# Pre-norm transformer block with causal grouped-query attention and gated feed-forward

A Trainium2 kernel in Tile, and a series of changes to it. Each change is traced through the code, then its result is given.

The kernel works through 32 groups (batch, query block `m`, half `hf`), four heads each, in four slots of eight groups. For group g + 2 TensorE writes plain scores into the PSUM tiles `pairs`, VectorE reduces them to negated row maxima in `low`, and a trip through DRAM puts these into spare rows of `qa`, so that `less_score` for group g yields scores with the maximum already subtracted. ScalarE takes exponentials, GPSIMD zeroes the above-diagonal part, and `averages` multiplies by values that carry columns of ones for the sums. Projections, output products and feed-forward of other batches are queued as steps with costs, which `fill` traces in the gaps between attention instructions. Dependencies follow the order in which the Python code traces the instructions, so a read must be traced after the write it needs.

## The inputs

The reference program's inputs, by name, type and shape:

~~~text
L0_attn_resid: float32 [4, 512, 512]
L0_attn_Wq: float32 [512, 512]
L0_attn_Wk: float32 [512, 128]
L0_attn_Wv: float32 [512, 128]
L0_attn_Wo: float32 [512, 512]
L0_ffn_W_gate: float32 [1376, 512]
L0_ffn_W_up: float32 [1376, 512]
L0_ffn_W_down: float32 [512, 1376]
~~~

## The kernel

This version passes the check below.

~~~python
import math
from collections import deque
from contextlib import ExitStack
import numpy as np
import concourse.bass as bass
import concourse.tile as tile
from concourse import mybir
from concourse.bass import ts
from concourse.masks import make_identity
from concourse._compat import with_exitstack
F32 = mybir.dt.float32
AF = mybir.ActivationFunctionType
ALU = mybir.AluOpType
PSUM = bass.MemoryType.PSUM
B, T, D = 4, 512, 512
NH, NKV, DH = 32, 8, 16
FF = 1376
P = 128
NT = T // P
NK = D // P
NF = (FF + P - 1) // P
EPS = 1e-5
MASKED = -1e30
BIG = 3.0e38
HEAD_ROWS = np.array(
    [
        (4 * (4 * t + r) + 2 * u + hf) * DH + d
        for t in range(2)
        for u in range(2)
        for r in range(4)
        for hf in range(2)
        for d in range(DH)
    ]
)
KEY_ROWS = np.array([(4 * t + r) * DH + d for r in range(4) for t in range(2) for d in range(DH)])
ROTATE = [16 * hf + (d + 8) % 16 for hf in range(2) for d in range(DH)]
SWAP = [(d + 16) % 32 for d in range(32)]
GROUPS = [(b, m, hf) for b in range(B) for m in range(4) for hf in range(2)]
def rope_table():
    f = np.float32
    idx = np.arange(0, DH, 2, dtype=f) / f(DH)
    freq = f(1.0 / (2.0 * math.pi)) * np.power(f(500000.0), -idx)
    factor, lo, hi, length = f(32.0), f(1.0), f(4.0), f(1024.0)
    scaled = np.where(freq < lo / length, freq / factor, freq)
    smooth = np.clip((length * freq - lo) / (hi - lo), f(0.0), f(1.0))
    mixed = (f(1.0) - smooth) * (freq / factor) + smooth * freq
    freq = np.where((freq >= lo / length) & (freq <= hi / length), mixed, scaled).astype(f)
    phase = f(2.0 * math.pi) * np.arange(T, dtype=f)[None, :] * freq[:, None]
    cos, sin = np.cos(phase), np.sin(phase)
    row = np.arange(P)
    d = row % DH
    sign = np.where(d < DH // 2, -1.0, 1.0).astype(f)[:, None]
    first = (row % 32 < DH).astype(f)[:, None]
    ones = [(row % 32 == at).astype(f)[:, None] for at in (16, 0)]
    return np.concatenate([cos[d % 8], sin[d % 8] * sign, first, f(1.0) - first, *ones], axis=1).astype(f)
@with_exitstack
def preln_block_kernel(
    ctx: ExitStack,
    tc: tile.TileContext,
    x: bass.AP,
    wq: bass.AP,
    wk: bass.AP,
    wv: bass.AP,
    wo: bass.AP,
    wg: bass.AP,
    wu: bass.AP,
    wd: bass.AP,
    rope: bass.AP,
    out: bass.AP,
):
    nc = tc.nc
    const = ctx.enter_context(tc.tile_pool(name="const", bufs=1))
    work = ctx.enter_context(tc.tile_pool(name="work", bufs=1))
    small = ctx.enter_context(tc.tile_pool(name="small", bufs=4))
    ps_sc = ctx.enter_context(tc.tile_pool(name="ps_sc", bufs=1, space=PSUM))
    ps_av = ctx.enter_context(tc.tile_pool(name="ps_av", bufs=1, space=PSUM))
    ps_mm = ctx.enter_context(tc.tile_pool(name="ps_mm", bufs=3, space=PSUM))
    dram = ctx.enter_context(tc.tile_pool(name="dram", bufs=1, space=bass.MemoryType.DRAM))
    ctx.enter_context(tc.manual_schedule())
    ident = const.tile([P, P], F32, name="ident")
    make_identity(nc, ident)
    neghalf = const.tile([P, 1], F32, name="neghalf")
    nc.gpsimd.memset(neghalf, -0.5)
    mask = const.tile([P, T], F32, name="mask")
    nc.gpsimd.memset(mask, 0.0)
    nc.gpsimd.affine_select(
        out=mask[:, T - P :],
        in_=mask[:, T - P :],
        compare_op=ALU.is_ge,
        fill=MASKED,
        base=0,
        pattern=[[-1, P]],
        channel_multiplier=1,
    )
    shared = const.tile([P, 3, 2, NK, P], F32, name="shared")
    flat = shared.rearrange("p a b k m -> p (a b k m)")
    wq_sb = flat[:, : NK * D].rearrange("p (k m) -> p k m", k=NK)
    wk_sb, wv_sb = shared[:, 2, 0, :, :], shared[:, 2, 1, :, :]
    wo_sb = const.tile([P, NK, D], F32, name="wo_sb")
    wd_sb = const.tile([P, NF, D], F32, name="wd_sb")
    rope_sb = const.tile([P, 2 * T + 4], F32, name="rope_sb")
    cos, sin = rope_sb[:, 0:T], rope_sb[:, T : 2 * T]
    first, second, one16, one0 = (rope_sb[:, 2 * T + n : 2 * T + n + 1] for n in range(4))
    halves = (first, second)
    low = [const.tile([P, 32], F32, name=f"low{n}") for n in range(3)]
    lowest = [dram.tile([P, 32], F32, name=f"lowest{n}") for n in range(2)]
    homes = [const.tile([P, NF, T], F32, name=f"home{n}") for n in range(3)] + [wd_sb]
    spill = dram.tile([P, NF, T], F32, name="spill")
    def values(n):
        return homes[n][:, 8:11, :].rearrange("p a c -> p (a c)").rearrange("p (j g d) -> p j g d", j=NT, g=NKV)
    cx = [const.tile([P, T], F32, name=f"cx{m}") for m in range(4)]
    e0 = const.tile([P, 4, T], F32, name="e0")
    e1 = const.tile([P, 4, T], F32, name="e1")
    e2 = const.tile([P, 4, 2 * P], F32, name="e2")
    xnTs = [const.tile([P, NK, T], F32, name=f"xnT{n}") for n in range(2)]
    xnT_of = {0: xnTs[0], 1: homes[3][:, :NK, :], 2: xnTs[0], 3: xnTs[1]}
    flip = [dram.tile([D, T], F32, name=f"flip{n}") for n in range(2)]
    pairs = [ps_sc.tile([P, 2, T], F32, name=f"sc{n}") for n in range(2)]
    plain, less = pairs
    av = ps_av.tile([P, T], F32, name="av")
    def load_w(t, src):
        nc.sync.dma_start(out=t, in_=src.rearrange("(k p) m -> p k m", p=P))
    full = deque()
    thin = [True]
    def emptied(n):
        for _ in range(n):
            for _, step in full.popleft():
                step()
    def bank():
        emptied(max(len(full) - 1, 0))
        return ps_mm.tile([P, T], F32, tag="mm", name="mm")
    xr = {}
    def load_xr(b, i):
        t = work.tile([P, D], F32, tag="xr", name="xr", bufs=6)
        nc.sync.dma_start(out=t, in_=x[b, ts(i, P), :])
        xr[b, i] = t
    def statistics(src):
        st = small.tile([P, 6], F32, tag="st", name="st")
        mv = small.tile([P, 2], F32, tag="mv", name="mv")
        rstd = small.tile([P, 1], F32, tag="rstd", name="rstd")
        nc.vector.bn_stats(st, src)
        nc.vector.bn_aggr(mv, st)
        nc.vector.tensor_scalar(rstd, mv[:, 1:2], EPS, None, ALU.add)
        nc.gpsimd.tensor_tensor(rstd, rstd, neghalf, ALU.pow)
        return src, mv, rstd
    def normalised(dst, found, by_act=False):
        src, mv, rstd = found
        if by_act:
            shift = mv[:, 1:2]
            nc.vector.tensor_scalar(shift, mv[:, 0:1], rstd, -1.0, ALU.mult, ALU.mult)
            nc.scalar.activation(dst, src, AF.Identity, bias=shift, scale=rstd)
        else:
            nc.vector.tensor_scalar(dst, src, mv[:, 0:1], rstd, ALU.subtract, ALU.mult)
    aside, later, later_act = deque(), deque(), deque()
    soon = deque()
    def do(queue, n=1):
        for _ in range(min(n, len(queue))):
            queue.popleft()[1]()
    def odd_steps(us, banks=True):
        for n in range(len(soon)):
            left, step = soon.popleft()
            if left > 0:
                soon.append((left - 1, step))
            else:
                aside.appendleft(step)
        while True:
            queue = (unread and later) or aside or (banks and full and full[0]) or later
            if not queue:
                return
            us -= queue[0][0]
            if us < -0.15:
                return
            do(queue)
            if full and not full[0]:
                full.popleft()
    narrow = [False]
    def product_of(out, lhsT, rhs, start, stop):
        if not narrow[0]:
            nc.tensor.matmul(out, lhsT=lhsT, rhs=rhs, start=start, stop=stop)
            return
        for c in range(0, out.shape[0], 32):
            nc.tensor.matmul(out[c : c + 32], lhsT=lhsT[:, c : c + 32], rhs=rhs, start=start, stop=stop)
    def transposed(xn, i, xnT):
        pt = bank()
        for k in range(NK):
            nc.tensor.transpose(pt[:, ts(k, P)], xn[:, ts(k, P)], ident)
        src = pt.rearrange("p (k q) -> p k q", k=NK)
        if i % 2 and not thin[0]:
            nc.vector.tensor_copy(xnT[:, :, ts(i, P)], src)
        else:
            nc.scalar.copy(xnT[:, :, ts(i, P)], src)
    def flipped(xn, i, n, dst, last=NT - 1):
        t = work.tile([P, D], F32, tag="g", name="xt", bufs=2)
        nc.vector.transpose(t, xn)
        turned = flip[n].rearrange("(c d) (i r s) -> i r d c s", d=32, r=4, s=32)
        for r in range(4):
            rows = t[32 * r : 32 * r + 32, :]
            nc.sync.dma_start(out=turned[i, r], in_=rows.rearrange("d (c s) -> d c s", s=32))
        for a in [i - 1, i] if i == last else [i - 1] if i > 0 else []:
            nc.sync.dma_start(out=dst[:, :, ts(a, P)], in_=flip[n].rearrange("(k p) t -> p k t", p=P)[:, :, ts(a, P)])
    def portions(products, finish, n=2):
        made = {}
        def part(a):
            if a == 0:
                made["ps"] = bank()
            for step in products[len(products) * a // n : len(products) * (a + 1) // n]:
                step(made["ps"])
            if a == n - 1:
                full.append(deque(finish(made["ps"])))
                if not thin[0]:
                    emptied(len(full))
        return [lambda a=a: part(a) for a in range(n)]
    def projected(w, m, xnT, finish):
        def product(ps, k, at):
            product_of(ps[:, at], w[:, k, ts(m, P)], xnT[:, k, at], k == 0, k == NK - 1)
        steps = [lambda ps, k=k, h=h: product(ps, k, ts(h, 2 * P)) for h in range(2) for k in range(NK)]
        return [(0.43, step) for step in portions(steps, finish, 8)]
    held = deque()
    holding = [False]
    def release():
        holding[0] = False
        while held:
            held.popleft()()
    def rotated(ps, dst, engine=nc.gpsimd):
        rot = work.tile([P, T], F32, tag="rot", name="rot", bufs=4)
        def put(step):
            held.append(step) if holding[0] and engine is nc.gpsimd else step()
        def sines():
            nc.vector.stream_shuffle(rot, ps, ROTATE)
            put(lambda: engine.tensor_tensor(rot, rot, sin, ALU.mult))
        def cosines():
            nc.vector.tensor_tensor(dst, ps, cos, ALU.mult)
            put(lambda: engine.tensor_tensor(dst, dst, rot, ALU.add))
        return [(0.73, sines), (0.69, cosines)]
    def both_steps(measure, norm, flip, tiles=range(NT), norm_us=0.6, flip_us=0.75):
        for i in tiles:
            yield 1.05, lambda i=i: measure(i)
            for a in [i - 1, i] if i == NT - 1 else [i - 1] if i > 0 else []:
                yield norm_us, lambda a=a: norm(a)
                yield flip_us, lambda a=a: flip(a)
    def both_steps_apart(measure, norm, flip, flip_us):
        steps = {"m": (1.05, measure), "n": (0.2, norm), "f": (flip_us, flip)}
        for kind, i in ("m0", "m1", "n0", "m2", "f0", "n1", "m3", "f1", "n2", "n3", "f2", "f3"):
            cost, step = steps[kind]
            yield cost, lambda step=step, i=int(i): step(i)
    def projections(b, n, early=False):
        home, xa, found, xn, ready = homes[n], {}, {}, {}, []
        xnT = xnT_of[b]
        def load(i):
            if early:
                xa[i] = xr[b, i]
            else:
                xa[i] = work.tile([P, D], F32, tag="xa", name="xa", bufs=4)
                nc.sync.dma_start(out=xa[i], in_=x[b, ts(i, P), :])
        def measure(i):
            found[i] = statistics(xa[i])
        def norm(i):
            xn[i] = work.tile([P, D], F32, tag="xa", name="xa", bufs=4) if early else xa[i]
            normalised(xn[i], found[i], by_act=b > 1)
        def flip(i):
            if b % 2:
                flipped(xn[i], i, 1, xnT)
            ready.append(i)
        def keys():
            def finish(ps):
                kr = work.tile([P, T], F32, tag="rot", name="kr", bufs=4)
                def spread():
                    release()
                    ks = work.tile([P, T], F32, tag="rot", name="ks", bufs=4)
                    nc.vector.stream_shuffle(ks, kr, SWAP)
                    for t, hf, src in ((0, 0, kr), (1, 1, kr), (0, 1, ks), (1, 0, ks)):
                        nc.gpsimd.tensor_scalar(
                            home[:, 4 + 2 * t + hf, :], src, halves[hf], (one16, one0)[hf], ALU.mult, ALU.add
                        )
                last = spread if early else lambda: soon.append((1, (0.75, spread)))
                return [*rotated(ps, kr, nc.vector if early else nc.gpsimd), (0.0, last)]
            return projected(wk_sb, 0, xnT, finish)
        def vals():
            def product(ps, i, k):
                product_of(ps[:, ts(i, P)], xnT[:, k, ts(i, P)], wv_sb[:, k, :], k == 0, k == NK - 1)
            def finish(ps):
                def copy():
                    nc.scalar.copy(
                        values(n)[:, :, :, DH : 2 * DH].rearrange("p i g d -> p (i g) d"),
                        ps.rearrange("p (a d) -> p a d", d=DH),
                    )
                return [(0.0, copy)]
            steps = [lambda ps, i=i, k=k: product(ps, i, k) for i in range(NT) for k in range(NK)]
            return [(0.45, step) for step in portions(steps, finish, 8)]
        def queries(m):
            engine = nc.vector if early and m == 0 else nc.gpsimd
            return projected(wq_sb, m, xnT, lambda ps: rotated(ps, home[:, m, :], engine))
        def begin():
            for i in range(NT):
                load(i)
            if b > 1:
                aside.extend(both_steps_apart(measure, norm, flip, 0.75 if b % 2 else 0.0))
            else:
                aside.extend(both_steps(measure, norm, flip, flip_us=0.75 if b % 2 else 0.0))
        def tail(i):
            while i not in ready:
                do(aside)
            if b % 2 == 0:
                transposed(xn[i], i, xnT)
        turned = [(0.0 if b % 2 else 0.45, lambda i=i: tail(i)) for i in range(NT)]
        rest = [*keys(), *queries(0), *vals()]
        for m in range(1, 4):
            rest += queries(m)
        return (0.0, begin), turned, rest
    def attended(b, by_pe=()):
        found, xn, ready = {}, {}, []
        def measure(i):
            found[i] = statistics(xr[b, i])
        def norm(i):
            xn[i] = work.tile([P, D], F32, tag="xa", name="xn", bufs=4)
            normalised(xn[i], found[i])
        def flip(i):
            if i not in by_pe:
                flipped(xn[i], i, b % 2, xnTs[0], last=NT - 1 - len(by_pe))
            ready.append(i)
        def outp(i):
            def product(ps, m):
                do(later, len(later))
                product_of(ps, cx[m][:, ts(i, P)], wo_sb[:, m, :], m == 0, m == 3)
            def finish(ps):
                def add():
                    nc.vector.tensor_tensor(xr[b, i], ps, xr[b, i], ALU.add)
                    aside.extend(both_steps(measure, norm, flip, [i]))
                return [(0.69, add)]
            return [(1.72, step) for step in portions([lambda ps, m=m: product(ps, m) for m in range(4)], finish)]
        def tail():
            while NT - 1 not in ready:
                do(aside)
            for i in by_pe:
                transposed(xn[i], i, xnTs[0])
        def begin():
            if (b, 0) not in xr:
                for i in range(NT):
                    load_xr(b, i)
        first = [(0.0, begin), *(step for i in range(NT) for step in outp(i))]
        return first, [(0.45 * len(by_pe), tail)]
    wgu = {}
    def load_f(c):
        if c >= B * NF or c in wgu:
            return
        f = c % NF
        n = min(P, FF - f * P)
        t = shared[:, (c + 2) % 3, :, :, :]
        for a, w in enumerate((wg, wu)):
            load_w(t[:, a, :, :n], w[:, f * P : f * P + n])
        wgu[c] = t
    def hidden(b, n):
        gs = {}
        def half(f, a):
            c = b * NF + f
            m = min(P, FF - f * P)
            def product(ps, k):
                if a == 0 and k == 0:
                    load_f(c + 2)
                product_of(ps[:m, :], wgu[c][:, a, k, :m], xnTs[0][:, k, :], k == 0, k == NK - 1)
            def finish(ps):
                return [(0.69, lambda: gated(ps))]
            def gated(ps):
                if a == 0:
                    gs[f] = work.tile([P, T], F32, tag="g", name="g", bufs=2)
                    nc.scalar.activation(gs[f][:m, :], ps[:m, :], AF.Tanh, scale=0.5)
                    nc.vector.scalar_tensor_tensor(gs[f][:m, :], gs[f][:m, :], 1.0, ps[:m, :], ALU.add, ALU.mult)
                else:
                    nc.vector.tensor_tensor(homes[n][:m, f, :], ps[:m, :], gs[f][:m, :], ALU.mult)
            return [(1.72, step) for step in portions([lambda ps, k=k: product(ps, k) for k in range(NK)], finish)]
        return [step for f in range(NF) for a in range(2) for step in half(f, a)]
    def down(b, n, tiles=range(NT)):
        py = {}
        def part(i, lo, hi):
            if lo == 0:
                py[i] = bank()
            for f in range(lo, hi):
                m = min(P, FF - f * P)
                product_of(py[i], homes[n][:m, f, ts(i, P)], wd_sb[:m, f, :], f == 0, f == NF - 1)
            if hi == NF:
                nc.vector.scalar_tensor_tensor(xr[b, i], py[i], 0.5, xr[b, i], ALU.mult, ALU.add)
                nc.sync.dma_start(out=out[b, ts(i, P), :], in_=xr[b, i])
        for i in tiles:
            for lo, hi in ((0, 2), (2, 4), (4, 6), (6, 8), (8, NF)):
                yield 0.858 * (hi - lo), lambda i=i, lo=lo, hi=hi: part(i, lo, hi)
    qa = {}
    def masked(g):
        if g >= len(GROUPS):
            return
        b, m, hf = GROUPS[g]
        qa[g] = work.tile([P, T], F32, tag="qa", name="qa", bufs=3)
        nc.gpsimd.tensor_scalar(qa[g], homes[HOME[b]][:, m, :], halves[hf], 1.0, ALU.mult, ALU.mult)
    def keys_of(g):
        b, m, hf = GROUPS[g]
        return homes[HOME[b]][:, 4 + 2 * (m // 2) + hf, :]
    def rows_of(r):
        return slice(32 * r, 32 * r + 32)
    def plain_score(g, r, i, dst, halves=(64, 0)):
        n = P * (i + 1)
        for c in halves:
            q = P * i + c
            m = n if c or i == NT - 1 else n - 64
            nc.tensor.matmul(
                dst[c : c + 64, :m],
                lhsT=qa[g][rows_of(r), q : q + 64],
                rhs=keys_of(g)[rows_of(r), :m],
                start=True,
                stop=True,
            )
    def less_score(g, r, j, dst):
        for c in (0, 64):
            k, at = P * j + c, c if j else 0
            nc.tensor.matmul(
                dst[c : c + 64, at:],
                lhsT=keys_of(g)[rows_of(r), k : k + 64],
                rhs=qa[g][rows_of(r), P * j + at :],
                start=True,
                stop=True,
            )
    def both_scores(h, g, visit):
        for c, i, j, heads in visit:
            for r in heads:
                if h < len(GROUPS):
                    plain_score(h, r, i, plain[:, r % 2, c : c + P * (i + 1)])
                else:
                    less_score(g, r, j, plain[:, r % 2, c : c + T - P * j])
            for r in (2, 3) if heads[0] == 0 else (0, 1):
                less_score(g, r, j, less[:, r % 2, c : c + T - P * j])
    def greatest(g, r, i, src):
        n = P * (i + 1)
        junk = work.tile([P, T], F32, tag="junk", name="junk")
        nc.vector.tensor_tensor_reduce(
            out=junk[:, :n],
            in0=src,
            in1=mask[:, T - n :],
            scale=-1.0,
            scalar=BIG,
            op0=ALU.add,
            op1=ALU.min,
            accum_out=low[g % 3][:, NT * r + i : NT * r + i + 1],
        )
    def all_greatest(h, visit):
        if h < len(GROUPS):
            for c, i, j, heads in visit:
                for r in heads:
                    greatest(h, r, i, plain[:, r % 2, c : c + P * (i + 1)])
    def last_visit(h, g):
        for r in range(4):
            less_score(g, r, 2, pairs[r // 2][:, r % 2, : 2 * P])
        if h < len(GROUPS):
            for half in (64, 0):
                for r in range(4):
                    plain_score(h, r, 1, pairs[r // 2][:, r % 2, 2 * P :], (half,))
        for n in (0, 1):
            heads = slice(2 * n, 2 * n + 2)
            exponentials(e2[:, heads, :], pairs[n][:, :, : 2 * P])
            causal(e2, 0, heads)
        release()
        masked(g + 3)
        if h < len(GROUPS):
            for r in range(4):
                greatest(h, r, 1, pairs[r // 2][:, r % 2, 2 * P :])
    def turned_round(g):
        if g >= len(GROUPS):
            return
        t = small.tile([P, 32], F32, tag="turned", name="turned", bufs=2)
        nc.vector.transpose(t, low[g % 3])
        nc.sync.dma_start(out=lowest[g % 2], in_=t)
    def laid_out(g):
        if g >= len(GROUPS):
            return
        rows = qa[g].rearrange("(r s) (i a q) -> r s i a q", r=4, i=NT, a=4)[:, 16 * (1 - GROUPS[g][2])]
        src = lowest[g % 2].rearrange("(a u r i) q -> u i r a q", a=4, u=2, r=4)[0]
        for i in range(NT):
            nc.sync.dma_start(out=rows[:, i], in_=src[i])
    def exponentials(dst, src):
        nc.scalar.activation(dst, src, AF.Exp, scale=1.0 / math.sqrt(DH))
    def causal(e, c, heads=slice(0, 4)):
        nc.gpsimd.affine_select(
            out=e[:, heads, c : c + P],
            in_=e[:, heads, c : c + P],
            compare_op=ALU.is_ge,
            fill=0.0,
            base=0,
            pattern=[[0, heads.stop - heads.start], [1, P]],
            channel_multiplier=-1,
        )
    us = {}
    unread = []
    def averages(g):
        b, m, hf = GROUPS[g]
        v = values(HOME[b])
        while unread:
            do(later)
        for j, e, c in ((0, e0, 0), (1, e1, 0), (3, e1, 3 * P), (2, e2, 0)):
            n = T - P * j
            for r in range(4):
                nc.tensor.matmul(
                    av[32 * r : 32 * r + 32, P * j :],
                    lhsT=v[:, j, 4 * (m // 2) + r, DH * (1 - hf) : DH * (3 - hf)],
                    rhs=e[:, r, c : c + n],
                    start=j == 0,
                    stop=j == 2,
                )
        def low_half():
            us[m] = work.tile([P, T], F32, tag="us", name="us", bufs=2)
            nc.scalar.mul(cx[m], av, first)
            nc.scalar.mul(us[m], av, second)
        def high_half():
            nc.vector.scalar_tensor_tensor(cx[m], av, second, cx[m], ALU.mult, ALU.add)
        def high_sums():
            unread.clear()
            nc.vector.scalar_tensor_tensor(us[m], av, first, us[m], ALU.mult, ALU.add)
        def inverse():
            turned = work.tile([P, T], F32, tag="inv", name="inv", bufs=2)
            nc.vector.transpose(turned, us[m])
            us[m, "t"] = turned.rearrange("p (c h s) -> p c h s", h=2, s=DH)
            us[m, "r"] = small.tile([P, T // 32, 2], F32, tag="inverse", name="inverse", bufs=2)
            for h in range(2):
                nc.vector.reciprocal(us[m, "r"][:, :, h : h + 1], us[m, "t"][:, :, 1 - h, 0:1])
        def copies():
            nc.vector.tensor_copy(us[m, "t"], us[m, "r"].unsqueeze(3).broadcast_to([P, T // 32, 2, DH]))
        def scaled():
            nc.vector.transpose(us[m], us[m, "t"].rearrange("p c h s -> p (c h s)"))
            nc.gpsimd.tensor_tensor(cx[m], cx[m], us[m], ALU.mult)
        if hf == 0:
            later_act.append((0.0, low_half))
        else:
            unread.append(m)
            later.extend(((0.75, high_half), (0.75, high_sums), (1.1, inverse), (0.5, copies), (0.75, scaled)))
    HOME = {0: 0, 1: 1, 2: 2, 3: 1}
    def load_columns(t, src, lo, hi):
        nc.sync.dma_start(out=t[:, :, lo:hi], in_=src[:, lo:hi].rearrange("(k p) m -> p k m", p=P))
    for i in range(NT):
        load_xr(0, i)
    nc.gpsimd.memset(values(0), 1.0)
    for t in low:
        nc.gpsimd.memset(t, 0.0)
    load_w(wk_sb, wk)
    nc.sync.dma_start(out=rope_sb, in_=rope)
    load_columns(wq_sb, wq, 0, P)
    (begin1, turned1, rest1), (begin2, turned2, rest2), (begin3, turned3, rest3) = (
        projections(b, b) for b in range(1, B)
    )
    begin, turned, start = projections(0, 0, early=True)
    begin[1]()
    do(aside, len(aside))
    begin1[1]()
    load_w(wv_sb, wv)
    load_columns(wq_sb, wq, P, D)
    load_w(wo_sb, wo)
    thin[0] = False
    for cost, step in turned:
        step()
    for cost, step in start[:4]:
        step()
    do(aside, 6)
    for cost, step in start[4:16]:
        step()
    masked(0)
    masked(1)
    do(aside, 3)
    for cost, step in start[16:28]:
        step()
    low_heads, high_heads = (0, 1), (2, 3)
    visits = (
        ((0, 3, 0, low_heads),),
        ((0, 3, 0, high_heads),),
        ((0, 2, 1, low_heads), (3 * P, 0, 3, low_heads)),
        ((0, 2, 1, high_heads), (3 * P, 0, 3, high_heads)),
    )
    def fill(steps, upto, done):
        while steps and done + steps[0][0] / 2 <= upto:
            cost, step = steps.popleft()
            step()
            done += cost
            if not thin[0]:
                do(aside, 2)
        return done
    thin[0] = True
    opening = deque([*start[28:], *turned1, begin2, *rest1[:16]])
    each = sum(cost for cost, _ in opening) / 6
    done = 0.0
    for h in range(2):
        for n, entries in enumerate((((0, 3),), ((0, 2), (3 * P, 0)), ((0, 1),))):
            for c, i in entries:
                for r in range(4):
                    plain_score(h, r, i, pairs[r // 2][:, r % 2, c : c + P * (i + 1)])
            for r in range(4):
                for c, i in entries:
                    greatest(h, r, i, pairs[r // 2][:, r % 2, c : c + P * (i + 1)])
            if n == 2:
                turned_round(h)
            odd_steps((1.5, 1.0, 2.7 - h)[n])
            if h == 0:
                nc.gpsimd.memset(values(n + 1), 1.0)
            done = fill(opening, each * (3 * h + n + 1), done)
        if h == 0:
            laid_out(0)
            masked(2)
    for cost, step in opening:
        step()
    def slot(b, steps):
        steps = deque(steps)
        total = sum(cost for cost, _ in steps)
        done, part = 0.0, 0.0
        groups = range(8 * b, 8 * b + 8)
        thin[0] = b == 0
        narrow[0] = True
        def gap(n):
            nonlocal done, part
            part += total * ((0.2, 0.225, 0.2875, 0.2875) if thin[0] else (0.19, 0.19, 0.22, 0.22, 0.18))[n] / 8
            done = fill(steps, part, done)
        for g in groups:
            h = g + 2
            laid_out(g + 1)
            for n, visit in enumerate(visits):
                e = (e0, e0, e1, e1)[n]
                if h < len(GROUPS):
                    both_scores(h, g, visit)
                    exponentials(e[:, slice(0, 2) if n % 2 else slice(2, 4), :], less)
                elif n % 2 == 0:
                    both_scores(h, g, visit)
                    exponentials(e[:, 2:4, :], less)
                    exponentials(e[:, 0:2, :], plain)
                if n == 1:
                    causal(e0, 0)
                if n == 3:
                    causal(e1, 0)
                    causal(e1, 3 * P)
                all_greatest(h, visit)
                if n == 2:
                    do(later_act)
                holding[0] = n == 3
                odd_steps((1.3, 0.95, 0.95, 1.05)[n] if thin[0] else 2.3, n < 3)
                gap(n)
            last_visit(h, g)
            turned_round(h)
            averages(g)
            odd_steps(1.4)
            if not thin[0]:
                gap(4)
        thin[0] = narrow[0] = False
        emptied(len(full))
        if b == B - 1:
            do(later, len(later))
        for cost, step in steps:
            step()
    def after(step):
        return 0.0, step
    def woven(before, others, behind):
        return [*others[:4], *before, *others[4:-1], *behind, others[-1]]
    def spilled():
        nc.scalar.dma_start(out=spill, in_=homes[3])
    def load_down():
        whole = FF // P
        load_w(wd_sb[:, :whole, :], wd[: whole * P, :])
        nc.sync.dma_start(out=wd_sb[: FF - whole * P, whole, :], in_=wd[whole * P :, :])
    def restored():
        nc.scalar.dma_start(out=homes[1], in_=spill)
    turns = [step for pair in zip(turned2, *[iter(rest1[-8:])] * 2) for step in pair]
    slot(0, [*rest1[16:-8], *turns, begin3, *rest2, *turned3, *rest3[:-24]])
    before, behind = attended(0, by_pe=(2, 3))
    tiles = list(down(0, 0))
    cut = len(tiles) // 2
    layer = hidden(0, 0)
    slot(
        1,
        [
            before[0],
            *rest3[-24:-12],
            *before[1:],
            after(lambda: load_f(0)),
            *rest3[-12:-1],
            *behind,
            rest3[-1],
            after(lambda: load_f(1)),
            *layer[:4],
            after(spilled),
            *layer[4:20],
            after(load_down),
            *layer[20:],
            *tiles[:cut],
        ],
    )
    before, behind = attended(1)
    tiles, others = list(down(1, 0)), tiles[cut:]
    slot(2, [after(restored), *woven(before, others, behind), *hidden(1, 0), *tiles[:cut]])
    before, behind = attended(2)
    tiles, others = list(down(2, 2)), tiles[cut:]
    cut -= 4
    slot(3, [*woven(before, others, behind), *hidden(2, 2), *tiles[:cut]])
    before, behind = attended(3)
    for cost, step in [*woven(before, tiles[cut:], behind), *hidden(3, 0), *down(3, 0)]:
        step()
        do(aside, 2)
def kernel(**inputs):
    import concourse.bacc as _bacc
    from concourse.bass_utils import run_bass_kernel_spmd as _run
    a = {name: np.asarray(v) for name, v in inputs.items()}
    arrays = {
        "x": a["L0_attn_resid"],
        "wq": a["L0_attn_Wq"][:, HEAD_ROWS],
        "wk": a["L0_attn_Wk"][:, KEY_ROWS],
        "wv": a["L0_attn_Wv"],
        "wo": a["L0_attn_Wo"][HEAD_ROWS, :],
        "wg": a["L0_ffn_W_gate"].T,
        "wu": a["L0_ffn_W_up"].T,
        "wd": a["L0_ffn_W_down"].T,
        "rope": rope_table(),
    }
    nc = _bacc.Bacc("TRN2", target_bir_lowering=False, num_devices=1)
    sent, args = {}, []
    for name, v in arrays.items():
        v = np.ascontiguousarray(v)
        sent[f"in_{name}"] = v
        args.append(nc.dram_tensor(f"in_{name}", v.shape, mybir.dt.from_np(v.dtype), kind="ExternalInput").ap())
    args.append(nc.dram_tensor("out_0", (B, T, D), F32, kind="ExternalOutput").ap())
    with tile.TileContext(nc) as tc:
        preln_block_kernel(tc, *args)
    r = _run(nc, [sent], core_ids=[0])
    return r.results[0]["out_0"]
~~~

## The check

Each version is built for the chip and then run in the instruction-level simulator with its race detector on. The run must end, and the outputs must be finite and agree with the reference within bounds. A version can fail by a data race (a PSUM bank conflict among them), a semaphore race, a deadlock, NaN or inf, wrong values, a read of memory that it has not written, or a refusal by the build. The simulator fills memory that was never written with NaN and refuses most reads of bytes that still belong to an earlier tile. Tile gives a tile its slot at its first write; tiles of one tag take their slots in the order in which the code first writes them, while other ready work may be reordered; a deadlock over slots is found when the kernel is built.

## Change 1, to the kernel above

~~~diff
--- before.py
+++ after.py
@@ -215,22 +215,14 @@
             product_of(ps[:, at], w[:, k, ts(m, P)], xnT[:, k, at], k == 0, k == NK - 1)
         steps = [lambda ps, k=k, h=h: product(ps, k, ts(h, 2 * P)) for h in range(2) for k in range(NK)]
         return [(0.43, step) for step in portions(steps, finish, 8)]
-    held = deque()
-    holding = [False]
-    def release():
-        holding[0] = False
-        while held:
-            held.popleft()()
     def rotated(ps, dst, engine=nc.gpsimd):
         rot = work.tile([P, T], F32, tag="rot", name="rot", bufs=4)
-        def put(step):
-            held.append(step) if holding[0] and engine is nc.gpsimd else step()
         def sines():
             nc.vector.stream_shuffle(rot, ps, ROTATE)
-            put(lambda: engine.tensor_tensor(rot, rot, sin, ALU.mult))
+            engine.tensor_tensor(rot, rot, sin, ALU.mult)
         def cosines():
             nc.vector.tensor_tensor(dst, ps, cos, ALU.mult)
-            put(lambda: engine.tensor_tensor(dst, dst, rot, ALU.add))
+            engine.tensor_tensor(dst, dst, rot, ALU.add)
         return [(0.73, sines), (0.69, cosines)]
     def both_steps(measure, norm, flip, tiles=range(NT), norm_us=0.6, flip_us=0.75):
         for i in tiles:
@@ -265,7 +257,6 @@
             def finish(ps):
                 kr = work.tile([P, T], F32, tag="rot", name="kr", bufs=4)
                 def spread():
-                    release()
                     ks = work.tile([P, T], F32, tag="rot", name="ks", bufs=4)
                     nc.vector.stream_shuffle(ks, kr, SWAP)
                     for t, hf, src in ((0, 0, kr), (1, 1, kr), (0, 1, ks), (1, 0, ks)):
@@ -447,15 +438,13 @@
     def last_visit(h, g):
         for r in range(4):
             less_score(g, r, 2, pairs[r // 2][:, r % 2, : 2 * P])
-        if h < len(GROUPS):
-            for half in (64, 0):
-                for r in range(4):
-                    plain_score(h, r, 1, pairs[r // 2][:, r % 2, 2 * P :], (half,))
+        for r in range(4):
+            if h < len(GROUPS):
+                plain_score(h, r, 1, pairs[r // 2][:, r % 2, 2 * P :])
         for n in (0, 1):
             heads = slice(2 * n, 2 * n + 2)
             exponentials(e2[:, heads, :], pairs[n][:, :, : 2 * P])
             causal(e2, 0, heads)
-        release()
         masked(g + 3)
         if h < len(GROUPS):
             for r in range(4):
@@ -609,7 +598,7 @@
         narrow[0] = True
         def gap(n):
             nonlocal done, part
-            part += total * ((0.2, 0.225, 0.2875, 0.2875) if thin[0] else (0.19, 0.19, 0.22, 0.22, 0.18))[n] / 8
+            part += total * ((0.2, 0.225, 0.2875, 0.2875)[n] if thin[0] else 0.2) / 8
             done = fill(steps, part, done)
         for g in groups:
             h = g + 2
@@ -631,7 +620,6 @@
                 all_greatest(h, visit)
                 if n == 2:
                     do(later_act)
-                holding[0] = n == 3
                 odd_steps((1.3, 0.95, 0.95, 1.05)[n] if thin[0] else 2.3, n < 3)
                 gap(n)
             last_visit(h, g)
~~~

The change removes `held`, `holding` and `release`, issues the operations of `rotated` at once, scores both halves of a head together in `last_visit`, and gives five equal gap shares outside `thin`. Two things are to be checked: whether every write to `homes` is still traced before `masked` and `keys_of` read it, and whether `plain_score` fills the columns from `2 * P` before `greatest` reads them.

`cosines` now writes `dst` on VectorE and adds `rot` on `engine` in one call, so no row of `homes` stays half finished. `slot(0)` keeps its four shares. `rest1[:16]`, keys and first queries of batch 1, run in `opening`; its other query products end at cost 15.72 of 47.0, in group 2, and `masked(8)` comes at g = 5. Batch 2 ends inside `slot(0)`; `masked(16)` comes at g = 13. For batch 3, `spilled` follows `rest3[-1]`, and `restored` is the first step at g = 16, before `masked(24)` at g = 21. Each write is traced first.

In `last_visit`, i = 1 and n = 256. c = 64 fills 256 columns of rows 64–127, c = 0 fills 192 of rows 0–63. Rows 0–63, columns 448–511 keep older scores: the loop `for h in range(2)` wrote all 512 columns with i = 3, and the Trainium skill's page "PSUM — Partial Sum Buffer" says a first matmul clears bits, not data. `mask` adds -1e30 there, so `greatest` never selects them.

Verdict: it passes the check.

Result: the version passed the check.

## Change 2, on top of change 1

~~~diff
--- before.py
+++ after.py
@@ -386,28 +386,12 @@
         return homes[HOME[b]][:, 4 + 2 * (m // 2) + hf, :]
     def rows_of(r):
         return slice(32 * r, 32 * r + 32)
-    def plain_score(g, r, i, dst, halves=(64, 0)):
-        n = P * (i + 1)
-        for c in halves:
-            q = P * i + c
-            m = n if c or i == NT - 1 else n - 64
-            nc.tensor.matmul(
-                dst[c : c + 64, :m],
-                lhsT=qa[g][rows_of(r), q : q + 64],
-                rhs=keys_of(g)[rows_of(r), :m],
-                start=True,
-                stop=True,
-            )
+    def plain_score(g, r, i, dst):
+        k = keys_of(g)[rows_of(r), : P * (i + 1)]
+        nc.tensor.matmul(dst, lhsT=qa[g][rows_of(r), ts(i, P)], rhs=k, start=True, stop=True)
     def less_score(g, r, j, dst):
-        for c in (0, 64):
-            k, at = P * j + c, c if j else 0
-            nc.tensor.matmul(
-                dst[c : c + 64, at:],
-                lhsT=keys_of(g)[rows_of(r), k : k + 64],
-                rhs=qa[g][rows_of(r), P * j + at :],
-                start=True,
-                stop=True,
-            )
+        k = keys_of(g)[rows_of(r), ts(j, P)]
+        nc.tensor.matmul(dst, lhsT=k, rhs=qa[g][rows_of(r), P * j :], start=True, stop=True)
     def both_scores(h, g, visit):
         for c, i, j, heads in visit:
             for r in heads:
@@ -598,7 +582,7 @@
         narrow[0] = True
         def gap(n):
             nonlocal done, part
-            part += total * ((0.2, 0.225, 0.2875, 0.2875)[n] if thin[0] else 0.2) / 8
+            part += total * ((0.2, 0.225, 0.2875, 0.2875) if thin[0] else (0.19, 0.19, 0.22, 0.22, 0.18))[n] / 8
             done = fill(steps, part, done)
         for g in groups:
             h = g + 2
~~~

The change replaces the paired 64-row products in `plain_score` and `less_score` with one 128-row product each, and restores the uneven gap shares. Two things are to be checked: whether every caller's `dst` has exactly the width of the product written into it, and whether the above-diagonal scores now computed are excluded by `mask` in `greatest` and by `causal` before `averages` reads them.

`plain_score` multiplies against `P * (i + 1)` key columns. The loop `for h in range(2)` and `both_scores` pass `c : c + P * (i + 1)`; `last_visit` passes `2 * P :`, 256 columns for i = 1. `less_score` streams T - P * j query columns; its callers pass `c : c + T - P * j`, or `: 2 * P` for j = 2, again 256. The widest product has 512 fp32 columns, one 2 KiB bank, and each `pairs[n][:, a, :]` is one bank. Every destination is filled on all 128 rows.

In plain scores the new entries have column above row in the last P columns. `mask[:, T - n :]` holds -1e30 there, and `greatest` takes the minimum of negated sums, so 1e30 loses to the row's own diagonal. In `less_score` they have query below key. `causal` fills 0.0 exactly there: `e0` at 0, `e1` at 0 and `3 * P`, `e2` at 0, which are j = 0, 1, 3 and 2. Each call follows its `exponentials` and precedes `averages(g)`. The uneven shares again sum to 1.

Verdict: it passes the check.

Result: the version passed the check.

## Change 3, on top of change 1

This one passes the check and is taken as given; some later changes start from it.

~~~diff
--- before.py
+++ after.py
@@ -215,14 +215,22 @@
             product_of(ps[:, at], w[:, k, ts(m, P)], xnT[:, k, at], k == 0, k == NK - 1)
         steps = [lambda ps, k=k, h=h: product(ps, k, ts(h, 2 * P)) for h in range(2) for k in range(NK)]
         return [(0.43, step) for step in portions(steps, finish, 8)]
+    held = deque()
+    holding = [False]
+    def release():
+        holding[0] = False
+        while held:
+            held.popleft()()
     def rotated(ps, dst, engine=nc.gpsimd):
         rot = work.tile([P, T], F32, tag="rot", name="rot", bufs=4)
+        def put(step):
+            held.append(step) if holding[0] and engine is nc.gpsimd else step()
         def sines():
             nc.vector.stream_shuffle(rot, ps, ROTATE)
-            engine.tensor_tensor(rot, rot, sin, ALU.mult)
+            put(lambda: engine.tensor_tensor(rot, rot, sin, ALU.mult))
         def cosines():
             nc.vector.tensor_tensor(dst, ps, cos, ALU.mult)
-            engine.tensor_tensor(dst, dst, rot, ALU.add)
+            put(lambda: engine.tensor_tensor(dst, dst, rot, ALU.add))
         return [(0.73, sines), (0.69, cosines)]
     def both_steps(measure, norm, flip, tiles=range(NT), norm_us=0.6, flip_us=0.75):
         for i in tiles:
~~~

## Change 4, on top of change 3

~~~diff
--- before.py
+++ after.py
@@ -265,6 +265,7 @@
             def finish(ps):
                 kr = work.tile([P, T], F32, tag="rot", name="kr", bufs=4)
                 def spread():
+                    release()
                     ks = work.tile([P, T], F32, tag="rot", name="ks", bufs=4)
                     nc.vector.stream_shuffle(ks, kr, SWAP)
                     for t, hf, src in ((0, 0, kr), (1, 1, kr), (0, 1, ks), (1, 0, ks)):
@@ -394,9 +395,9 @@
         return homes[HOME[b]][:, 4 + 2 * (m // 2) + hf, :]
     def rows_of(r):
         return slice(32 * r, 32 * r + 32)
-    def plain_score(g, r, i, dst, halves=(64, 0)):
+    def plain_score(g, r, i, dst):
         n = P * (i + 1)
-        for c in halves:
+        for c in (64, 0):
             q = P * i + c
             m = n if c or i == NT - 1 else n - 64
             nc.tensor.matmul(
@@ -408,11 +409,11 @@
             )
     def less_score(g, r, j, dst):
         for c in (0, 64):
-            k, at = P * j + c, c if j else 0
+            k = P * j + c
             nc.tensor.matmul(
-                dst[c : c + 64, at:],
+                dst[c : c + 64, c:],
                 lhsT=keys_of(g)[rows_of(r), k : k + 64],
-                rhs=qa[g][rows_of(r), P * j + at :],
+                rhs=qa[g][rows_of(r), k:],
                 start=True,
                 stop=True,
             )
@@ -453,6 +454,7 @@
             heads = slice(2 * n, 2 * n + 2)
             exponentials(e2[:, heads, :], pairs[n][:, :, : 2 * P])
             causal(e2, 0, heads)
+        release()
         masked(g + 3)
         if h < len(GROUPS):
             for r in range(4):
@@ -606,7 +608,7 @@
         narrow[0] = True
         def gap(n):
             nonlocal done, part
-            part += total * ((0.2, 0.225, 0.2875, 0.2875)[n] if thin[0] else 0.2) / 8
+            part += total * ((0.2, 0.225, 0.2875, 0.2875) if thin[0] else (0.19, 0.19, 0.22, 0.22, 0.18))[n] / 8
             done = fill(steps, part, done)
         for g in groups:
             h = g + 2
@@ -628,6 +630,7 @@
                 all_greatest(h, visit)
                 if n == 2:
                     do(later_act)
+                holding[0] = n == 3
                 odd_steps((1.3, 0.95, 0.95, 1.05)[n] if thin[0] else 2.3, n < 3)
                 gap(n)
             last_visit(h, g)
~~~

The change restores the `release` calls, the setting of `holding` and the uneven gap shares, drops the `halves` parameter, and starts each `less_score` product at column `c` for every `j`. Two things are to be checked: whether the skipped block at `j == 0` holds written data that `causal` zeroes before `averages`, and whether `release` issues held additions before `spread` or `masked` reads their results.

At `j == 0` the c = 64 product now writes `dst[64:128, 64:]` and leaves rows 64–127, columns 0–63. Before any `less_score`, the loop `for h in range(2)` runs `plain_score` with i = 3 on four heads; its c = 64 product covers rows 64–127 and all 512 columns of both `pairs`. The Trainium skill's page "PSUM — Partial Sum Buffer" says a first matmul clears only bits and unwritten bytes keep readable data. `exponentials` thus reads old scores there. The block has query below key, so `causal(e0, 0)` at n = 1 fills it with 0.0 in all four heads, before `averages(g)`.

`put` appends only from `holding[0] = n == 3` until a `release`, and `last_visit` of the same group calls one. `masked(g + 3)` stands on the next line, so query rows are complete. `spread` calls `release` before shuffling `kr`. `spilled` also reads `homes[3]`: `rest3[-1]`, midpoint 24.77, falls into `gap(3)` of group 9, which reaches 27.19; `spilled`, at 31.86, falls into `gap(0)` of group 10, after the release.

Verdict: it passes the check.

Result: the version passed the check.

## Change 5, on top of change 3

~~~diff
--- before.py
+++ after.py
@@ -265,6 +265,7 @@
             def finish(ps):
                 kr = work.tile([P, T], F32, tag="rot", name="kr", bufs=4)
                 def spread():
+                    release()
                     ks = work.tile([P, T], F32, tag="rot", name="ks", bufs=4)
                     nc.vector.stream_shuffle(ks, kr, SWAP)
                     for t, hf, src in ((0, 0, kr), (1, 1, kr), (0, 1, ks), (1, 0, ks)):
@@ -394,11 +395,11 @@
         return homes[HOME[b]][:, 4 + 2 * (m // 2) + hf, :]
     def rows_of(r):
         return slice(32 * r, 32 * r + 32)
-    def plain_score(g, r, i, dst, halves=(64, 0)):
+    def plain_score(g, r, i, dst):
         n = P * (i + 1)
-        for c in halves:
+        for c in (64, 0):
             q = P * i + c
-            m = n if c or i == NT - 1 else n - 64
+            m = n if c else n - 64
             nc.tensor.matmul(
                 dst[c : c + 64, :m],
                 lhsT=qa[g][rows_of(r), q : q + 64],
@@ -408,11 +409,11 @@
             )
     def less_score(g, r, j, dst):
         for c in (0, 64):
-            k, at = P * j + c, c if j else 0
+            k = P * j + c
             nc.tensor.matmul(
-                dst[c : c + 64, at:],
+                dst[c : c + 64, c:],
                 lhsT=keys_of(g)[rows_of(r), k : k + 64],
-                rhs=qa[g][rows_of(r), P * j + at :],
+                rhs=qa[g][rows_of(r), k:],
                 start=True,
                 stop=True,
             )
@@ -453,6 +454,7 @@
             heads = slice(2 * n, 2 * n + 2)
             exponentials(e2[:, heads, :], pairs[n][:, :, : 2 * P])
             causal(e2, 0, heads)
+        release()
         masked(g + 3)
         if h < len(GROUPS):
             for r in range(4):
@@ -606,7 +608,7 @@
         narrow[0] = True
         def gap(n):
             nonlocal done, part
-            part += total * ((0.2, 0.225, 0.2875, 0.2875)[n] if thin[0] else 0.2) / 8
+            part += total * ((0.2, 0.225, 0.2875, 0.2875) if thin[0] else (0.19, 0.19, 0.22, 0.22, 0.18))[n] / 8
             done = fill(steps, part, done)
         for g in groups:
             h = g + 2
@@ -628,6 +630,7 @@
                 all_greatest(h, visit)
                 if n == 2:
                     do(later_act)
+                holding[0] = n == 3
                 odd_steps((1.3, 0.95, 0.95, 1.05)[n] if thin[0] else 2.3, n < 3)
                 gap(n)
             last_visit(h, g)
~~~

The change restores holding and uneven gap shares, and makes `plain_score` and `less_score` skip the above-diagonal 64-by-64 block of every diagonal tile, including `i == NT - 1` and `j == 0`. Two things are to be checked: whether rows 0–63, columns 448–511 of `pairs` are written before `greatest` first reads them, and whether the block skipped at `j == 0` is written before `exponentials` reads it.

The loop `for h in range(2)` makes the first writes to `pairs`. With h = 0 and i = 3, n is 512. The c = 64 product writes rows 64–127 in 512 columns. The c = 0 product now takes m = n - 64 = 448, so in each of the four banks rows 0–63, columns 448–511 stay unwritten: 64 by 64 words. The four heads' products are followed at once by `greatest(h, r, i, ...)`. Its first call, r = 0, passes `pairs[0][:, 0, 0:512]` as `in0`, all 128 rows. `mask` is added only after `in0` has been read, so it does not spare the read of the missing block.

The block skipped at `j == 0`, rows 64–127 and columns 0–63, is covered by the c = 64 products of the same loop; `exponentials` reads it only in `slot(0)`, later than the read above. On a chip a leftover of ordinary size would vanish under -1e30. The simulator refuses the read of never-written PSUM in `pairs[0]`.

Verdict: it reads memory that it has not written, or goes out of bounds.

Result: the version read memory that it had not written, or went out of bounds.

~~~text
RuntimeError: Attempt to read data for psum tensor sc0_113 (id: 1) accessed memory that's partially uninitialized
~~~

## Change 6, on top of change 3

~~~diff
--- before.py
+++ after.py
@@ -265,6 +265,7 @@
             def finish(ps):
                 kr = work.tile([P, T], F32, tag="rot", name="kr", bufs=4)
                 def spread():
+                    release()
                     ks = work.tile([P, T], F32, tag="rot", name="ks", bufs=4)
                     nc.vector.stream_shuffle(ks, kr, SWAP)
                     for t, hf, src in ((0, 0, kr), (1, 1, kr), (0, 1, ks), (1, 0, ks)):
@@ -394,9 +395,9 @@
         return homes[HOME[b]][:, 4 + 2 * (m // 2) + hf, :]
     def rows_of(r):
         return slice(32 * r, 32 * r + 32)
-    def plain_score(g, r, i, dst, halves=(64, 0)):
+    def plain_score(g, r, i, dst):
         n = P * (i + 1)
-        for c in halves:
+        for c in (64, 0):
             q = P * i + c
             m = n if c or i == NT - 1 else n - 64
             nc.tensor.matmul(
@@ -453,6 +454,7 @@
             heads = slice(2 * n, 2 * n + 2)
             exponentials(e2[:, heads, :], pairs[n][:, :, : 2 * P])
             causal(e2, 0, heads)
+        release()
         masked(g + 3)
         if h < len(GROUPS):
             for r in range(4):
@@ -606,7 +608,7 @@
         narrow[0] = True
         def gap(n):
             nonlocal done, part
-            part += total * ((0.2, 0.225, 0.2875, 0.2875)[n] if thin[0] else 0.2) / 8
+            part += total * ((0.2, 0.225, 0.2875, 0.2875) if thin[0] else (0.19, 0.19, 0.22, 0.22, 0.18))[n] / 8
             done = fill(steps, part, done)
         for g in groups:
             h = g + 2
@@ -628,6 +630,7 @@
                 all_greatest(h, visit)
                 if n == 2:
                     do(later_act)
+                holding[0] = n == 3
                 odd_steps((1.3, 0.95, 0.95, 1.05)[n] if thin[0] else 2.3, n < 3)
                 gap(n)
             last_visit(h, g)
~~~

The change restores the `release` calls, the setting of `holding` and the uneven gap shares, and fixes the half order inside `plain_score` in place of its `halves` parameter. Two things are to be checked: whether every `plain_score` caller leaves only written or masked scores for `greatest`, and whether each operation in `held` is issued before `spread`, `masked` or a score product reads its result.

The loop `for h in range(2)` begins with i = 3, where m = n = 512 for both halves, so all of both `pairs` is written. For i < 3 the c = 0 product stops 64 columns short. In that loop, in `both_scores` and in `last_visit`, rows 0–63 of the tile's last 64 columns then keep an older score. `mask[:, T - n :]` holds -1e30 where column exceeds row in its last P columns, which covers this block. `greatest` takes the minimum of negated sums, and 1e30 loses to the row's own diagonal.

`put` appends from `holding[0] = n == 3` until a `release`; `popleft` keeps the multiplication ahead of the addition. For keys `dst` is `kr`, and `spread` calls `release` before `stream_shuffle(ks, kr, SWAP)`. For queries `dst` is a row of `homes`, read by `masked(g + 3)` one line after `release()` in `last_visit`. Score products read `qa`, made by `masked`, and rows 4–7 of `homes`, made by `spread`; both are traced behind a `release`. `spilled` reads `homes[3]` too: `rest3[-1]` runs in `gap(3)` of group 9 and `spilled` in `gap(0)` of group 10, after the release of group 9.

Verdict: it passes the check.

Result: the version passed the check.

## Change 7, on top of change 2

~~~diff
--- before.py
+++ after.py
@@ -215,14 +215,22 @@
             product_of(ps[:, at], w[:, k, ts(m, P)], xnT[:, k, at], k == 0, k == NK - 1)
         steps = [lambda ps, k=k, h=h: product(ps, k, ts(h, 2 * P)) for h in range(2) for k in range(NK)]
         return [(0.43, step) for step in portions(steps, finish, 8)]
+    held = deque()
+    holding = [False]
+    def release():
+        holding[0] = False
+        while held:
+            held.popleft()()
     def rotated(ps, dst, engine=nc.gpsimd):
         rot = work.tile([P, T], F32, tag="rot", name="rot", bufs=4)
+        def put(step):
+            held.append(step) if holding[0] and engine is nc.gpsimd else step()
         def sines():
             nc.vector.stream_shuffle(rot, ps, ROTATE)
-            engine.tensor_tensor(rot, rot, sin, ALU.mult)
+            put(lambda: engine.tensor_tensor(rot, rot, sin, ALU.mult))
         def cosines():
             nc.vector.tensor_tensor(dst, ps, cos, ALU.mult)
-            engine.tensor_tensor(dst, dst, rot, ALU.add)
+            put(lambda: engine.tensor_tensor(dst, dst, rot, ALU.add))
         return [(0.73, sines), (0.69, cosines)]
     def both_steps(measure, norm, flip, tiles=range(NT), norm_us=0.6, flip_us=0.75):
         for i in tiles:
@@ -582,7 +590,7 @@
         narrow[0] = True
         def gap(n):
             nonlocal done, part
-            part += total * ((0.2, 0.225, 0.2875, 0.2875) if thin[0] else (0.19, 0.19, 0.22, 0.22, 0.18))[n] / 8
+            part += total * ((0.2, 0.225, 0.2875, 0.2875)[n] if thin[0] else 0.2) / 8
             done = fill(steps, part, done)
         for g in groups:
             h = g + 2
~~~

The change adds `held`, `holding`, `release` and `put`, passes the second operation of `sines` and of `cosines` through `put`, and makes the gap shares equal outside `thin`. Two things are to be checked: whether `put` issues every operation at once, given what sets `holding[0]`, and whether the new pacing still traces writes to `homes` before `masked` and the score products read them.

`holding[0]` receives a value in `holding = [False]` and in `holding[0] = False` inside `release`; both are False. `put` tests `holding[0] and engine is nc.gpsimd`, so it takes `step()` each time. `sines` issues the shuffle and then the product with `sin`; `cosines` issues the product with `cos` and then the addition, each before it returns.

The shares 5 * 0.2 sum to 1 and apply only to slots 1 to 3. In `slot(0)` the query products of batch 1 end at 15.72 of 47.0, in group 2, against `masked(8)` at g = 5, and batch 2 ends before `masked(16)` at g = 13. In `slot(1)`, total 119.5, a finished product is emptied at once since `thin[0]` is False. `rest3[-1]`, midpoint 24.77, runs in `gap(3)` of group 9, which reaches 26.90; `spilled`, at 31.86, runs in `gap(0)` of group 10, which reaches 32.87. `restored` is the first step of `slot(2)`, at g = 16, before `masked(24)` at g = 21 and the products with its keys at g = 22.

Verdict: it passes the check.

Result: the version passed the check.
